# Key matching in the on-chip gather reads the turned keys straight from PSUM; the ScalarE copy, its buffer and its semaphore are removed

A Trainium2 kernel in raw Bass, reviewed for correctness before it was run.

## The reference

~~~python
import numpy as np
import jax
import jax.numpy as jnp
def _softmax(x, axis=-1):
    return jax.nn.softmax(x, axis=axis)
def _gelu(x):
    return jax.nn.gelu(x, approximate=True)
def _silu(x):
    return jax.nn.silu(x)
def _sigmoid(x):
    return jax.nn.sigmoid(x)
def _layernorm(x, axis=-1, eps=1e-05):
    m = jnp.mean(x, axis=axis, keepdims=True)
    v = jnp.var(x, axis=axis, keepdims=True)
    return (x - m) / jnp.sqrt(v + eps)
def _scatter_add(tgt, idx, src, axis=0):
    return tgt.at[idx].add(src)
def _segment_sum(src, seg, n):
    return jax.ops.segment_sum(src, seg, n)
kernel_name = 'mk_gnn_preln_d1_gnn_r8_2806d4'
def setup_inputs(seed: int=0):
    np.random.seed(seed)
    _w = jnp.asarray
    def _rec_inputs():
        import jax
        import jax.numpy as jnp
        _gk = jax.random.key(seed)
        x = -0.000202 + 1 * jax.random.normal(jax.random.fold_in(_gk, 1), (12500, 64), jnp.float32)
        src = jax.random.randint(jax.random.fold_in(_gk, 2), (400000,), 0, 12500, jnp.int32)
        dst = jax.random.randint(jax.random.fold_in(_gk, 3), (400000,), 0, 12500, jnp.int32)
        _o = jnp.argsort(dst, stable=True)
        src = src[_o]
        dst = dst[_o]
        return (x, src, dst)
    x, src, dst = _rec_inputs()
    def _L0_gnn_setup():
        import jax, jax.numpy as jnp
        import numpy as np
        N_NODES = 12500
        N_EDGES = 200000
        IN_CH = 64
        OUT_CH = 64
        key = jax.random.key(seed)
        k1, k2, k3, k4 = jax.random.split(key, 4)
        x = jax.random.normal(k1, (N_NODES, IN_CH), dtype=jnp.float32)
        edge_index = jax.random.randint(k2, (2, N_EDGES), 0, N_NODES, dtype=jnp.int64)
        W1 = jax.random.normal(k3, (2 * IN_CH, OUT_CH), dtype=jnp.float32) * (1.0 / np.sqrt(2 * IN_CH))
        b1 = jnp.zeros((OUT_CH,), dtype=jnp.float32)
        W2 = jax.random.normal(k4, (OUT_CH, OUT_CH), dtype=jnp.float32) * (1.0 / np.sqrt(OUT_CH))
        b2 = jnp.zeros((OUT_CH,), dtype=jnp.float32)
        return {'x': x, 'edge_index': edge_index, 'W1': W1, 'b1': b1, 'W2': W2, 'b2': b2}
    _L0_gnn_all = _L0_gnn_setup()
    _L0_gnn_in = {k: v for k, v in _L0_gnn_all.items() if k in ('W1', 'b1', 'W2', 'b2')}
    del _L0_gnn_all
    return {'x': x, 'src': src, 'dst': dst, 'L0_gnn_W1': _L0_gnn_in['W1'], 'L0_gnn_b1': _L0_gnn_in['b1'], 'L0_gnn_W2': _L0_gnn_in['W2'], 'L0_gnn_b2': _L0_gnn_in['b2']}
def reference(x, src, dst, L0_gnn_W1, L0_gnn_b1, L0_gnn_W2, L0_gnn_b2):
    import jax
    import jax.numpy as jnp
    def _L0_gnn_ref(x, edge_index, W1, b1, W2, b2):
        import jax, jax.numpy as jnp
        import numpy as np
        N_NODES = 12500
        N_EDGES = 200000
        IN_CH = 64
        OUT_CH = 64
        src = edge_index[0]
        dst = edge_index[1]
        x_i = x[dst]
        x_j = x[src]
        feat = jnp.concatenate([x_i, x_j - x_i], axis=-1)
        h = jnp.maximum(feat @ W1 + b1, 0.0) @ W2 + b2
        out = jax.ops.segment_max(h, dst, num_segments=x.shape[0])
        return jnp.where(jnp.isneginf(out), 0.0, out)
    edge_index = jnp.stack([src, dst])
    h = jnp.maximum(_layernorm(x, axis=-1), 0.0)
    x = x + _L0_gnn_ref(h, edge_index, L0_gnn_W1, L0_gnn_b1, L0_gnn_W2, L0_gnn_b2)
    return x
_drawn_inputs = setup_inputs
def setup_inputs(seed=0):
    import zlib
    import numpy as np
    out = dict(_drawn_inputs(seed))
    spreads = {'L0_gnn_b1': (0.0, 0.1), 'L0_gnn_b2': (0.0, 0.1)}
    factors = {}
    for name, (base, spread) in spreads.items():
        noise = np.random.default_rng([zlib.crc32(name.encode()), seed]).standard_normal(out[name].shape)
        drawn = base * np.exp(spread * noise) if base else spread * noise
        out[name] = jnp.asarray(drawn.astype(out[name].dtype))
    for name, factor in factors.items():
        out[name] = (out[name] * factor).astype(out[name].dtype)
    return out
~~~

## The kernel before

This version passed the check below.

Parts that the change does not touch are left out, as marked.

~~~python
from contextlib import ExitStack
import concourse.bass as bass
from concourse import mybir
F32 = mybir.dt.float32
BF16 = mybir.dt.bfloat16
FP16 = mybir.dt.float16
I32 = mybir.dt.int32
ALU = mybir.AluOpType
ACT = mybir.ActivationFunctionType
AX_X = mybir.AxisListType.X
FLT_MAX = 3.4028234663852886e38
EPS = 1e-5
P = 128
def edge_conv(nc, x, src, dst, W1, b1, W2, b2, out):
    N, C = x.shape
    E = src.shape[0]
    TILES = E // P
    CHUNK = 12
    RING = 26
    ITERS = TILES // (CHUNK * RING)
    CHUNKS = ITERS * RING
    TAIL = TILES - CHUNKS * CHUNK
    assert E == P * TILES and 0 < TAIL <= 8 and TAIL % 2 == 1
    W = CHUNK * C
    GROUP = 8
    GROUPS = (CHUNK + GROUP - 1) // GROUP
    NP = 125
    NJ = N // NP
    assert NP * NJ == N
    PIECES, PJ = 5, NJ // 5
    BLOCK = 320
    SAMPLES = E // BLOCK
    SCOLS = SAMPLES // NP
    assert SCOLS * NP == SAMPLES
    BLK_RING = 23
    BATCH = 10
    SEARCHES = NJ + 1
    AE_RING = 2
    KEEP = RING // 2
    SQUARES_AT, BLOCKS_AT = RING - 15, RING - 13
    assert RING % AE_RING == 0 and RING % 2 == 0 and BLK_RING * BLOCK <= 13 * W
    ZW, ZREP = 1250, 2
    ZEROS = TILES * C // (ZW * ZREP)
    OUT_OF_RANGE = float(1 << 22)
    OCTET = 8
    PAGES = -(-N // (OCTET * P))
    PARTS = 3
    QUARTER = 32
    assert N - (PAGES - 1) * OCTET * P <= OCTET * QUARTER and PARTS * QUARTER <= P
    KEYS_AHEAD, MATCH_AHEAD, PICK_AHEAD, CHOOSE_AHEAD = 4, 3, 2, 1
    FREE = 2
    GATHERED = CHUNK - 1
    PAGES_FIRST = PAGES // 2 + 1
    with ExitStack() as ctx:
        def sb(name, shape, dt=F32):
            return ctx.enter_context(nc.sbuf_tensor(name, shape, dt))
        def psum(name, shape, dt=F32):
            return ctx.enter_context(nc.psum_tensor(name, shape, dt))
        def sem(name):
            return ctx.enter_context(nc.semaphore(name))
        a_table = nc.dram_tensor("a_table", [N, C], F32).ap()
        b_table = nc.dram_tensor("b_table", [N, C], F32).ap()
        a_edges = nc.dram_tensor("a_edges", [E, C], F32).ap()
        states = nc.dram_tensor("states", [E, C], F32).ap()
# ... lines 65 to 115 left out
        diag = sb("diag", [P, 2, P])
        caps = sb("caps", [C, 2, P])
        carry = sb("carry", [C, P])
        carry_cap = sb("carry_cap", [C, P])
        head = sb("head", [P, C])
        head_new = sb("head_new", [P, C])
        page_i = sb("page_i", [P, PAGES], I32)
        ident_h = sb("ident_h", [P, P], FP16)
        ones_h = sb("ones_h", [P, P], FP16)
        page_keys = sb("page_keys", [P, PAGES], FP16)
        octets = sb("octets", [P, OCTET])
        key_bits = sb("key_bits", [P, 2, 2], I32)
        key_octet = sb("key_octet", [P, 2, 2])
        key_is = dst_all[:, 0:PAGES * P].bitcast(BF16).rearrange(
            "p (s g e) -> p s g e", s=2, e=P)
        behind = dst_all[:, PAGES * P:PAGES * P + 2 * P + OCTET * C + RING * OCTET]
        key_diag = behind[:, 0:P].bitcast(FP16).rearrange("p (s e) -> p s e", s=2)
        key_row = behind[:, P:2 * P].bitcast(FP16).rearrange("p (s e) -> p s e", s=2)
        masked = behind[:, 2 * P:2 * P + OCTET * C].bitcast(F32).rearrange(
            "p (o c) -> p o c", c=C)
        octet_is = behind[:, 2 * P + OCTET * C:].bitcast(F32).rearrange(
            "p (k o) -> p k o", o=OCTET)
        ps_t = psum("ps_t", [P, GROUPS, 512])
        ps_m = psum("ps_m", [P, GROUPS, 512])
        ps_s = psum("ps_s", [P, 512])
        ps_g = psum("ps_g", [P, 2, 512])
        ps_k = ps_s[:, 0:P]
        x_loaded = [sem(f"x_loaded{q}") for q in range(PIECES)]
        weights_loaded = sem("weights_loaded")
        w2_loaded = sem("w2_loaded")
        samples_loaded = sem("samples_loaded")
        dst_loaded = sem("dst_loaded")
        zero_row_set = sem("zero_row_set")
        zeros_stored = [sem(f"zeros_stored{s}") for s in range(2)]
        w2_cleared = sem("w2_cleared")
        pool_const = sem("pool_const")
        pool_step = sem("pool_step")
        pool_ranks = sem("pool_ranks")
        dve_step = sem("dve_step")
        fill_step = sem("fill_step")
        max_step = sem("max_step")
        consts_set = sem("consts_set")
# ... lines 158 to 195 left out
        state_stored = [sem(f"state_stored{s}") for s in range(2)]
        last_turned = sem("last_turned")
        carry_ready = sem("carry_ready")
        carry_turned = sem("carry_turned")
        head_loaded = sem("head_loaded")
        head_ready = sem("head_ready")
        head_stored = sem("head_stored")
        maxima_preset = sem("maxima_preset")
        maxima = [sem(f"maxima{g}") for g in range(NJ // BATCH)]
        x_again = sem("x_again")
        out_ready = sem("out_ready")
        out_stored = sem("out_stored")
        page_loaded = [sem(f"page_loaded{s}") for s in range(2)]
        page_part = sem("page_part")
        page_left = sem("page_left")
        table_ready = sem("table_ready")
        picks_set = sem("picks_set")
        keys_spread = sem("keys_spread")
        keys_turned = sem("keys_turned")
        keys_ready = sem("keys_ready")
        keys_matched = sem("keys_matched")
        picked = sem("picked")
        chosen = sem("chosen")
        bits_split = sem("bits_split")
        bits_converted = sem("bits_converted")
        octet_masked = sem("octet_masked")
        octets_marked = sem("octets_marked")
        x_nodes = x.rearrange("(p j) c -> p j c", p=NP)
        out_nodes = out.rearrange("(p j) c -> p j c", p=NP)
        a_nodes = a_table.rearrange("(p j) c -> p j c", p=NP)
        b_nodes = b_table.rearrange("(p j) c -> p j c", p=NP)
        src_lanes = src.rearrange("(p t) -> p t", p=P)
        dst_lanes = dst.rearrange("(p t) -> p t", p=P)
        dst_blocks = dst.rearrange("(b k) -> b k", k=BLOCK)
        a_lanes = a_edges.rearrange("(p t) c -> p (t c)", p=P)
# ... lines 231 to 239 left out
        def _(sp):
            for q in range(PIECES):
                sp.dma_start(xs[0:NP, q * PJ:(q + 1) * PJ, :],
                             x_nodes[:, q * PJ:(q + 1) * PJ, :]).then_inc(x_loaded[q], 16)
            sp.dma_start(b1_rows[0:NP, :], b1.rearrange("(o c) -> o c", o=1).to_broadcast((NP, C))
                         ).then_inc(weights_loaded, 16)
            sp.dma_start(b2_rows[0:NP, :], b2.rearrange("(o c) -> o c", o=1).to_broadcast((NP, C))
                         ).then_inc(weights_loaded, 16)
            sp.wait_ge(w2_cleared, 1)
            for h in range(2):
                sp.dma_start(w2_diag[h * C:(h + 1) * C, h, :], W2).then_inc(w2_loaded, 16)
            sp.dma_start(src_idx[:, :, :].rearrange("p r k -> p (r k)"),
                         src_lanes[:, 0:RING * CHUNK]).then_inc(src_first, 16)
            sp.dma_start(dst_all[:, 1:], dst_lanes).then_inc(dst_loaded, 16)
            zero_row = state[:, :, :].rearrange("p s w -> p (s w)")[:, 0:ZW].rearrange(
                "p (r w) -> p r w", r=1).to_broadcast((P, ZREP, ZW))
            sp.wait_ge(zero_row_set, 1)
            store_b = {9 + 2 * q: q for q in range(PIECES)}
            def clear(z, half, turn):
                if turn is not None:
                    sp.wait_ge(zeros_stored[half], turn)
                sp.dma_start(a_lanes[:, bass.ds(z * ZW * ZREP, ZW * ZREP)].rearrange("p (r w) -> p r w", w=ZW),
                             zero_row).then_inc(zeros_stored[half], 16)
            def load_page(g):
                if g == 0:
# ... lines 265 to 278 left out
            BUSY = 18
# ... lines 280 to 295 left out
            for half in range(2):
                sp.wait_ge(zeros_stored[half], 16 * ZEROS // 2)
            sp.wait_ge(a_scattered, 16 * NJ)
            sp.wait_ge(page_part, PAGES * PARTS)
            sp.wait_ge(bits_split, KEYS_AHEAD)
            def load_a(c, k, tiles=CHUNK):
                sp.wait_ge(a_free, c + 1)
# ... lines 303 to 318 left out
            load_a(CHUNKS, RING, TAIL)
            sp.wait_ge(picked, CHUNKS + PICK_AHEAD + FREE)
            sp.wait_ge(head_stored, 16)
            sp.dma_start(xs[0:NP, :, :], x_nodes).then_inc(x_again, 16)
# ... lines 323 to 328 left out
        def _(pool):
            nc.gpsimd.iota(rank_i[:, :], pattern=[[1, P + 1]], base=0, channel_multiplier=0).then_inc(pool_ranks, 1)
            nc.gpsimd.iota(page_i[:, :], pattern=[[P, PAGES]], base=0, channel_multiplier=1).then_inc(pool_ranks, 1)
            nc.gpsimd.iota(nid_i[0:NP, :], pattern=[[1, SEARCHES]], base=0, channel_multiplier=NJ).then_inc(pool_const, 1)
            nc.gpsimd.memset(ones[:, :], 1.0).then_inc(pool_step, 1)
            nc.gpsimd.memset(ident[:, :], 0.0).then_inc(pool_step, 1)
            nc.gpsimd.iota(lane_i[:, 0:1], pattern=[[0, 1]], base=-1, channel_multiplier=TILES).then_inc(pool_const, 1)
            pool.wait_ge(pool_step, 2)
# ... lines 337 to 359 left out
            for half in range(2):
                pool.wait_ge(zeros_stored[half], 16 * ZEROS // 2)
            def scatter_a(a, b):
                for j in range(a, b):
# ... lines 364 to 369 left out
            nc.gpsimd.indirect_dma_start(
                out=a_fill[:, AE_RING - 1, W - C:W], out_offset=None,
                in_=a_table, in_offset=at(dst_all[:, :], 1)).then_inc(fill_init, 16)
            scatter_a(BATCH, NJ)
            gather_chunk(RING - 1)
# ... lines 375 to 385 left out
            nc.gpsimd.indirect_dma_start(
                out=head[:, :], out_offset=None, in_=states, in_offset=at(lane_i, 1)).then_inc(head_loaded, 16)
            pool.wait_ge(head_ready, 1)
            nc.gpsimd.indirect_dma_start(
                out=states, out_offset=at(lane_i, 1), in_=head_new[:, :], in_offset=None).then_inc(head_stored, 16)
            pool.wait_ge(head_stored, 16)
            pool.wait_ge(maxima_preset, 1)
# ... lines 393 to 397 left out
        def _(act):
            act.dma_start(smp_i[0:NP, :], dst_blocks[:, 0:1].rearrange("(p m) o -> p (m o)", p=NP),
                          allow_slow_non_contiguous=True).then_inc(samples_loaded, 16)
            act.dma_start(dst_all[1:P, 0:1], dst_lanes[0:P - 1, TILES - 1:TILES],
                          allow_slow_non_contiguous=True).then_inc(dst_loaded, 16)
            for h in range(2):
                act.dma_start(w1_raw[h * C:(h + 1) * C, :, :],
# ... lines 405 to 425 left out
            def evacuate(g):
# ... lines 427 to 431 left out
                if g >= 1:
                    act.wait_ge(a_ready, g)
                    nc.scalar.activation(xs[0:NP, 4 * (g - 1):4 * g, :],
                                         ps_m[0:NP, (g - 1) % 2, :].rearrange("p (j w) -> p j w", j=4)[:, :, C:2 * C],
                                         ACT.Copy).then_inc(b_ready, 1)
            act.wait_ge(consts_set, 1)
            for q in range(PIECES):
# ... lines 439 to 443 left out
            for g in range(NJ // 4 + 1):
                evacuate(g)
                count_blocks(max(counted[0], 6 * PIECES + g - 2))
            count_blocks(SEARCHES)
            act.wait_ge(blk_used, SEARCHES)
            act.wait_ge(lane_idx_ready, 1)
            nc.scalar.activation(junk_act[:, 0:TILES], dst_all[:, 1:], ACT.Sign, scale=-1.0, bias=lane[:, 0:1],
                                 accum_out=lane[:, 1:2]).then_inc(first_count, 1)
            def flags(c, k, tiles=CHUNK):
                now = same[:, bass.ds(c * CHUNK, CHUNK)]
                nc.scalar.activation(keep[:, k % KEEP, 0, :], now, ACT.Relu)
                nc.scalar.activation(keep[:, k % KEEP, 1, :], now, ACT.Copy, scale=FLT_MAX).then_inc(keep_ready, 1)
            def spread_keys(c, k):
                act.wait_ge(bits_split, c + 1)
                act.wait_ge(octets_marked, c - 1 + FREE)
                nc.scalar.activation(key_octet[:, k % 2, :], key_bits[:, k % 2, :], ACT.Copy).then_inc(bits_converted, 1)
                act.wait_ge(bits_converted, c + 1)
                act.wait_ge(keys_turned, c - 1 + FREE)
                nc.scalar.activation(key_diag[:, k % 2, :], ident_h[:, :], ACT.Copy,
                                     scale=key_octet[:, k % 2, 0:1]).then_inc(keys_spread, 1)
            def mask(c, k):
                act.wait_ge(picked, c + 1 + FREE)
                act.wait_ge(octets_marked, c + 1 + FREE)
                act.wait_ge(chosen, c + FREE)
                for o in range(OCTET):
                    last = nc.scalar.activation(masked[:, o, :], ps_g[:, k % 2, o * C:(o + 1) * C], ACT.Copy,
                                                scale=octet_is[:, k % RING, o:o + 1])
                last.then_inc(octet_masked, 1)
            def copy_keys(c, k):
                act.wait_ge(keys_turned, c + 1 + FREE)
                act.wait_ge(keys_matched, c - 1 + FREE)
                nc.scalar.activation(key_row[:, k % 2, :], ps_k, ACT.Copy).then_inc(keys_ready, 1)
            def step(c, k, tiles=CHUNK):
                if tiles == CHUNK:
                    flags(c + 1, k + 1)
                    spread_keys(c + KEYS_AHEAD, k + KEYS_AHEAD)
                for g, n in groups(tiles):
                    act.wait_ge(z_turned, c * GROUPS + g + 1)
                    full = n // 2 * P
                    last = nc.scalar.activation(zt[:, g, 0:full], ps_t[:, g, 0:full], ACT.Relu)
                    if n % 2:
                        last = nc.scalar.activation(zt[0:C, g, full:full + P], ps_t[0:C, g, full:full + P], ACT.Relu)
                    last.then_inc(relu_done, 1)
                if tiles == CHUNK:
                    mask(c + CHOOSE_AHEAD, k + CHOOSE_AHEAD)
                    copy_keys(c + KEYS_AHEAD, k + KEYS_AHEAD)
                act.wait_ge(max_step, c * CHUNK + tiles + 1)
                act.dma_start(state_lanes[:, bass.ds(c * W, tiles * C)], state[:, k % 2, 0:tiles * C]
                              ).then_inc(state_stored[k % 2], 16)
            for g in range(PAGES):
                page_loads = g // 2 + 1
                if g == PAGES - 1:
                    page_loads += PARTS * (1 + (N % OCTET > 0)) - 1
                act.wait_ge(page_loaded[g % 2], 16 * page_loads)
                if g == 0:
                    act.wait_ge(b_stored, 16 * PIECES)
                for t in range(PARTS):
                    if t >= 1:
                        act.wait_ge(page_left, 1 + g * (PARTS - 1) + t)
                    nc.scalar.activation(table[:, g, t, :], page[:, g % 2, :], ACT.Copy).then_inc(page_part, 1)
            act.wait_ge(page_part, PAGES * PARTS)
            for t in range(1, PARTS):
                quarter = slice(t * QUARTER, (t + 1) * QUARTER)
                nc.scalar.activation(table[quarter, PAGES - 1, 0, :], table[quarter, PAGES - 1, t, :],
                                     ACT.Copy).then_inc(table_ready, 1)
            act.wait_ge(same_ready, 1)
            flags(0, 0)
            for half in range(2):
                act.sem_inc(state_stored[half], 16)
            act.sem_inc(keys_ready, 1)
            act.sem_inc(octet_masked, FREE)
            act.sem_inc(keys_spread, FREE)
            for c in range(-KEYS_AHEAD, 0):
                spread_keys(c + KEYS_AHEAD, c + KEYS_AHEAD)
                copy_keys(c + KEYS_AHEAD, c + KEYS_AHEAD)
            mask(0, 0)
            act.wait_ge(a_scattered, 16 * NJ)
            nc.scalar.activation(a_rows[0:NP, :, :], b2_rows[0:NP, :].rearrange("p (o c) -> p o c", o=1)
                                 .to_broadcast((NP, NJ, C)), ACT.Copy, scale=-1.0).then_inc(maxima_preset, 1)
            with act.Fori(0, ITERS) as i:
                for k in range(RING):
                    step(i * RING + k, k)
            step(CHUNKS, 0, TAIL)
            act.wait_ge(state_stored[0], 16 * (CHUNKS // 2 + 2))
            act.wait_ge(state_stored[1], 16 * (CHUNKS // 2 + 1))
        @block.tensor
        def _(pe):
            pe.wait_ge(samples_marked, 1)
            for m in range(SCOLS):
                nc.tensor.matmul(ps_s[0:NP, 0:SEARCHES], above[0:NP, m, 0:NP], ones_b[0:NP, :], start=m == 0, stop=False)
                last = nc.tensor.matmul(ps_s[0:NP, 0:SEARCHES], inside[0:NP, m, 0:NP], column[0:NP, m, :],
                                        start=False, stop=m == SCOLS - 1)
            last.then_inc(samples_counted, 1)
            pe.wait_ge(pool_const, 3)
            def turn_h(g):
                if 4 * g % PJ == 0:
                    pe.wait_ge(h_ready, 4 * g // PJ + 1)
                if g >= 2:
                    pe.wait_ge(ht_ready, g - 1)
                for a in range(2):
                    last = nc.tensor.transpose(ps_t[:, g % 2, a * NP:(a + 1) * NP],
                                               xs[0:NP, 4 * g + 2 * a:4 * g + 2 * a + 2, :].rearrange("p j c -> p (j c)"),
                                               ident[0:NP, 0:NP])
                last.then_inc(ht_ps, 1)
            def products(g):
                pe.wait_ge(ht_ready, g + 1)
                if g >= 2:
                    pe.wait_ge(a_ready, g - 1)
                    pe.wait_ge(b_ready, g - 1)
                for a in range(2):
                    last = nc.tensor.matmul(ps_m[0:NP, g % 2, a * 2 * P:(a + 1) * 2 * P], ht[:, g % 2, a * NP:(a + 1) * NP],
                                            w1_diag[:, :, :, :].rearrange("p h w n -> p (h w n)"), start=True, stop=True)
                last.then_inc(ab_ps, 1)
            pe.wait_ge(w1_ready, 4)
            for g in range(NJ // 4 + 1):
                if g < NJ // 4:
                    turn_h(g)
                if g >= 1:
                    products(g - 1)
            pe.wait_ge(blk_ready, 1)
            pe.wait_ge(diag_ready, 1)
            for f in range(2):
                last = nc.tensor.matmul(ps_s[0:C, f * P:(f + 1) * P], ones[:, 0:C], diag[:, f, :], start=True, stop=True)
            last.then_inc(caps_ps, 1)
            pe.wait_ge(w2_loaded, 32)
            pe.wait_ge(a_ready, NJ // 4)
            pe.wait_ge(b_ready, NJ // 4)
            w2_pair = w2_diag[:, :, :].rearrange("p h n -> p (h n)")
            def turn_keys(c, k):
                pe.wait_ge(keys_spread, c + 1 + FREE)
                pe.wait_ge(keys_ready, c + 1)
                nc.tensor.matmul(ps_k, ones_h[:, :], key_diag[:, k % 2, :], start=True, stop=True).then_inc(keys_turned, 1)
            def pick(c, k, pages):
                half = k % 2
                if pages[0] == 0:
                    pe.wait_ge(keys_matched, c + 1 + FREE)
                    pe.wait_ge(octet_masked, c - 1 + FREE)
                for g in pages:
                    for t in range(PARTS if g < PAGES - 1 else 1):
                        last = nc.tensor.matmul(ps_g[:, half, :], key_is[:, half, g, :], table[:, g, t, :],
                                                start=(g, t) == (0, 0), stop=g == PAGES - 1)
                if pages[-1] == PAGES - 1:
                    last.then_inc(picked, 1)
            def step(c, k, tiles=CHUNK):
                whole = tiles == CHUNK
                for g, n in groups(tiles):
                    pe.wait_ge(z_ready, c * GROUPS + g + 1)
                    for a, m in pairs(n):
                        t = g * GROUP + a
                        last = nc.tensor.transpose(ps_t[0:m * C, g, a * C:a * C + P],
                                                   rows[:, k, t * C:(t + m) * C], ident[:, :])
                    last.then_inc(z_turned, 1)
                if whole:
                    pick(c + PICK_AHEAD, k + PICK_AHEAD, range(PAGES_FIRST))
                for g, n in groups(tiles):
                    pe.wait_ge(relu_done, c * GROUPS + g + 1)
                    for a, m in pairs(n):
                        last = nc.tensor.matmul(ps_m[:, g, a * C:(a + m) * C], zt[0:m * C, g, a * C:a * C + P],
                                                w2_pair[0:m * C, 0:m * C], start=True, stop=True)
                    last.then_inc(messages, 1)
                if whole:
                    turn_keys(c + KEYS_AHEAD, k + KEYS_AHEAD)
                    pick(c + PICK_AHEAD, k + PICK_AHEAD, range(PAGES_FIRST, PAGES))
            pe.sem_inc(picked, FREE)
            pe.sem_inc(keys_turned, FREE)
            pe.wait_ge(table_ready, PARTS - 1)
            pe.wait_ge(caps_ready, 1)
            for c in range(-KEYS_AHEAD, 0):
                turn_keys(c + KEYS_AHEAD, c + KEYS_AHEAD)
                if c >= -PICK_AHEAD:
                    pick(c + PICK_AHEAD, c + PICK_AHEAD, range(PAGES))
            with pe.Fori(0, ITERS) as i:
                for k in range(RING):
                    step(i * RING + k, k)
            step(CHUNKS, 0, TAIL)
            pe.wait_ge(max_step, CHUNKS * CHUNK + TAIL + 1)
            nc.tensor.transpose(ps_s[0:C, P:2 * P], state[:, 0, (TAIL - 1) * C:TAIL * C], ident[:, :]).then_inc(last_turned, 1)
            pe.wait_ge(carry_ready, 1)
            nc.tensor.transpose(ps_s[:, 2 * P:2 * P + C], carry_cap[:, :], ident[0:C, 0:C]).then_inc(carry_turned, 1)
        @block.vector
        def _(dve):
            steps = [0]
            def link(instruction):
                steps[0] += 1
                instruction.then_inc(dve_step, 1)
                dve.wait_ge(dve_step, steps[0])
            nc.vector.memset(w2_diag[:, :, :], 0.0).then_inc(w2_cleared, 1)
            nc.vector.memset(state[:, :, :], 0.0).then_inc(zero_row_set, 1)
            nc.vector.memset(eps[:, :], EPS)
            nc.vector.memset(page[:, :, :], 0.0).then_inc(page_left, 1)
            link(nc.vector.memset(w1_diag[:, :, :, :], 0.0))
            nc.vector.memset(ones_b[:, :], 1.0)
            nc.vector.memset(same[:, TILES:], 0.0)
            nc.vector.memset(dst_all[0:1, 0:1], -1)
            nc.vector.memset(ones_h[:, :], 1.0)
            dve.wait_ge(pool_ranks, 2)
            link(nc.vector.tensor_copy(rank[:, :], rank_i[:, :]))
            link(nc.vector.tensor_scalar(base[:, :], rank[:, 0:P], float(NJ), None, ALU.mult))
            dve.wait_ge(samples_loaded, 16)
            link(nc.vector.tensor_copy(smp[0:NP, 0, :], smp_i[0:NP, :]))
            for m in range(SCOLS):
                last = nc.vector.tensor_scalar(above[0:NP, m, 0:NP], base[0:NP, 0:NP], smp[0:NP, 0, m:m + 1], None, ALU.is_gt)
            link(last)
            link(nc.vector.tensor_reduce(smp[0:NP, 1, :], above[0:NP, :, 0:NP], AX_X, ALU.add))
            link(nc.vector.tensor_scalar(smp[0:NP, 2, :], smp[0:NP, 1, :], -1.0, float(NP - 1), ALU.mult, ALU.add))
            link(nc.vector.scalar_tensor_tensor(smp[0:NP, 3, :], smp[0:NP, 2, :], -float(NJ), smp[0:NP, 0, :],
                                                ALU.mult, ALU.add))
            for m in range(SCOLS):
# ... lines 652 to 657 left out
            dve.wait_ge(samples_counted, 1)
            link(nc.vector.tensor_scalar(blk[0:NP, :], ps_s[0:NP, 0:SEARCHES], -1.0, 0.0, ALU.add, ALU.max))
            nc.vector.tensor_copy(blk_idx[0:NP, :], blk[0:NP, :]).then_inc(blk_ready, 1)
            dve.wait_ge(weights_loaded, 64)
            for h in range(2):
                half = slice(h * C, (h + 1) * C)
                nc.vector.tensor_tensor(w1_diag[half, h, 0, :], w1_raw[half, 0, :], w1_raw[half, 1, :],
                                        ALU.subtract).then_inc(w1_ready, 1)
                nc.vector.tensor_copy(w1_diag[half, h, 1, :], w1_raw[half, 1, :]).then_inc(w1_ready, 1)
            def piece(q):
                return xs[0:NP, q * PJ:(q + 1) * PJ, :]
# ... lines 669 to 689 left out
            def lanes():
                dve.wait_ge(dst_loaded, 32)
                nc.vector.tensor_scalar(lane[:, 0:1], dst_all[:, 1:2], 0.5, None, ALU.add).then_inc(lane_idx_ready, 1)
                link(nc.vector.tensor_tensor(same[:, 0:TILES], dst_all[:, 1:], dst_all[:, 0:TILES], ALU.is_equal))
                link(nc.vector.tensor_tensor(lane[:, 2:3], dst_all[:, 1:2], dst_all[:, TILES:TILES + 1], ALU.is_equal))
                link(nc.vector.tensor_tensor(lane[:, 3:4], lane[:, 2:3], same[:, 0:1], ALU.mult))
                dve.wait_ge(pool_const, 3)
                nc.vector.tensor_scalar(diag[:, 0, :], ident[:, :], same[:, 0:1], None, ALU.mult)
                nc.vector.tensor_scalar(diag[:, 1, :], ident[:, :], lane[:, 3:4], None, ALU.mult).then_inc(diag_ready, 1)
                dve.wait_ge(diag_ready, 1)
                nc.vector.tensor_scalar(same[:, 0:TILES], same[:, 0:TILES], 2.0, -1.0, ALU.mult, ALU.add).then_inc(same_ready, 1)
# ... lines 701 to 726 left out
            for t in range(1, PARTS):
                quarter = page_keys[t * QUARTER:(t + 1) * QUARTER, PAGES - 1:PAGES]
                nc.vector.tensor_scalar(quarter, quarter, -float(t * QUARTER), None, ALU.add)
            nc.vector.tensor_copy(octets[:, :], rank[:, 0:OCTET]).then_inc(picks_set, 1)
            for g in range(PAGES):
                for t in range(PARTS - 1):
# ... lines 733 to 735 left out
            for half in range(2):
                dve.wait_ge(zeros_stored[half], 16 * ZEROS // 2)
            nc.vector.memset(state[:, 1, W - C:W], -FLT_MAX).then_inc(a_free, AE_RING - 1)
            dve.wait_ge(fill_init, 16)
            dve.wait_ge(a_free, AE_RING - 1)
# ... lines 741 to 750 left out
            def fill(c, k, t):
# ... lines 752 to 757 left out
                if t == 1:
                    dve.sem_inc(a_free, 1)
                here = a_fill[:, slot, t * C:(t + 1) * C]
                nc.vector.scalar_tensor_tensor(here, before, keep[:, k % KEEP, 0, t:t + 1], here,
                                               ALU.mult, ALU.add).then_inc(fill_step, 1)
            def add(c, k, i, tiles=CHUNK):
                dve.wait_ge(fill_step, (c + 1) * CHUNK)
                if tiles == CHUNK:
                    dve.wait_ge(gathered[k], (i + 1) * 16 * GATHERED)
                    dve.wait_ge(chosen, c + 1 + FREE)
                else:
                    dve.wait_ge(gathered[k], (ITERS * GATHERED + tiles) * 16)
# ... lines 770 to 773 left out
            def maximum(c, k, t):
                half = k % 2
                g, r = divmod(t, GROUP)
                if r == 0:
                    dve.wait_ge(messages, c * GROUPS + g + 1)
                if t == 0:
                    before = state[:, 1 - half, W - C:W]
                else:
                    before = state[:, half, (t - 1) * C:t * C]
                dve.wait_ge(max_step, c * CHUNK + t + 1)
                nc.vector.scalar_tensor_tensor(state[:, half, t * C:(t + 1) * C], before,
                                               keep[:, k % KEEP, 1, t:t + 1], ps_m[:, g, r * C:(r + 1) * C],
                                               ALU.min, ALU.max).then_inc(max_step, 1)
            def split_src(c, k, i):
                column = src_idx[:, k, CHUNK - 1:CHUNK]
                dve.wait_ge(src_loaded[k // 2], (i + 1) * 32)
                dve.wait_ge(keys_spread, c - 1 + FREE)
                nc.vector.tensor_scalar(key_bits[:, k % 2, 0:1], column, 3, None, ALU.logical_shift_right)
                nc.vector.tensor_scalar(key_bits[:, k % 2, 1:2], column, OCTET - 1, None,
                                        ALU.bitwise_and).then_inc(bits_split, 1)
            def mark_octets(c, k):
                dve.wait_ge(bits_converted, c + 1)
                nc.vector.tensor_scalar(octet_is[:, k, :], octets[:, :], key_octet[:, k % 2, 1:2], None,
                                        ALU.is_equal).then_inc(octets_marked, 1)
            def match_keys(c, k):
                half = k % 2
                dve.wait_ge(keys_ready, c + 1 + 1)
                dve.wait_ge(picked, c - 1 + FREE)
                nc.vector.tensor_tensor(
                    key_is[:, half, :, :],
                    key_row[:, half, :].rearrange("p (o e) -> p o e", o=1).to_broadcast((P, PAGES, P)),
                    page_keys[:, :].rearrange("p (g o) -> p g o", o=1).to_broadcast((P, PAGES, P)),
                    ALU.is_equal).then_inc(keys_matched, 1)
            def choose(c, k):
                dve.wait_ge(octet_masked, c + 1 + FREE)
                nc.vector.tensor_reduce(rows[:, k, W - C:W], masked[:, :, :].rearrange("p o c -> p c o"),
                                        AX_X, ALU.add).then_inc(chosen, 1)
            def prepare_picks(c, k, i, match=True):
                def ahead(chunks):
                    return c + chunks, (k + chunks) % RING
                split_src(*ahead(KEYS_AHEAD), i + (k + KEYS_AHEAD) // RING)
                if match:
                    match_keys(*ahead(MATCH_AHEAD))
                mark_octets(*ahead(KEYS_AHEAD))
            for c in range(-KEYS_AHEAD, 0):
                prepare_picks(c, c, 0, match=c >= -MATCH_AHEAD)
            choose(0, 0)
            LEAD = 2
# ... lines 822 to 824 left out
            with dve.Fori(0, ITERS) as i:
                for k in range(RING):
# ... lines 827 to 829 left out
                    fill_ready(c + 1, (k + 1) % RING, i + (k + 1) // RING)
                    dve.wait_ge(state_stored[k % 2], (i * (RING // 2) + k // 2 + 1) * 16)
                    for t in range(CHUNK + LEAD):
                        if t == CHUNK - 2:
                            choose(c + CHOOSE_AHEAD, (k + CHOOSE_AHEAD) % RING)
                        if t < CHUNK:
                            fill(c + 1, (k + 1) % RING, t)
                        if t >= LEAD:
                            maximum(c, k, t - LEAD)
            add(CHUNKS, 0, ITERS, TAIL)
            dve.wait_ge(state_stored[0], (ITERS * (RING // 2) + 1) * 16)
            for t in range(TAIL):
                maximum(CHUNKS, 0, t)
            dve.wait_ge(last_turned, 1)
            nc.vector.memset(carry[:, 0:1], -FLT_MAX)
            link(nc.vector.tensor_tensor_scan(carry[:, 1:P], caps[:, 1, 0:P - 1], ps_s[0:C, P:2 * P - 1], -FLT_MAX,
                                              ALU.min, ALU.max))
            nc.vector.tensor_tensor(carry_cap[:, :], carry[:, :], caps[:, 0, :], ALU.min).then_inc(carry_ready, 1)
            dve.wait_ge(carry_turned, 1)
            dve.wait_ge(head_loaded, 16)
            nc.vector.tensor_tensor(head_new[:, :], head[:, :], ps_s[:, 2 * P:2 * P + C], ALU.max).then_inc(head_ready, 1)
            dve.wait_ge(x_again, 16)
            for g in range(NJ // BATCH):
                dve.wait_ge(maxima[g], 16 * BATCH)
                part = a_rows[0:NP, g * BATCH:(g + 1) * BATCH, :]
                link(nc.vector.tensor_tensor(part, part, b2_rows[0:NP, :].rearrange("p (o c) -> p o c", o=1)
                                             .to_broadcast((NP, BATCH, C)), ALU.add))
                nc.vector.tensor_tensor(part, part, xs[0:NP, g * BATCH:(g + 1) * BATCH, :], ALU.add).then_inc(out_ready, 1)
_INS = ["x", "src", "dst", "L0_gnn_W1", "L0_gnn_b1", "L0_gnn_W2", "L0_gnn_b2"]
def kernel(**inputs):
    import numpy as _np
    import concourse.bacc as _bacc
    from concourse import mybir as _mybir
    from concourse.bass_utils import run_bass_kernel_spmd as _run
    nc = _bacc.Bacc("TRN2", target_bir_lowering=False, num_devices=1)
    arrays, args = {}, []
    for name in _INS:
        a = _np.ascontiguousarray(inputs[name])
        arrays[f"in_{name}_dram"] = a
        args.append(nc.dram_tensor(f"in_{name}_dram", a.shape, _mybir.dt.from_np(a.dtype), kind="ExternalInput").ap())
    shape = arrays["in_x_dram"].shape
    args.append(nc.dram_tensor("out_dram", shape, _mybir.dt.float32, kind="ExternalOutput").ap())
# ... lines 872 to 875 left out
~~~

## The change

The broadcast keys that TensorE produces for the on-chip gather used to be copied by ScalarE into an SBUF row before VectorE compared them with `page_keys`. This version drops that copy and lets VectorE compare from PSUM. `ps_k` becomes two slots chosen by `k % 2`, so that TensorE can turn the next chunk's keys while the previous ones are matched. The carry transposes at the end move to later columns of `ps_s`, and the semaphore `keys_ready` goes away.

~~~diff
--- before.py
+++ after.py
@@ -127,20 +127,19 @@
         key_bits = sb("key_bits", [P, 2, 2], I32)
         key_octet = sb("key_octet", [P, 2, 2])
         key_is = dst_all[:, 0:PAGES * P].bitcast(BF16).rearrange(
             "p (s g e) -> p s g e", s=2, e=P)
-        behind = dst_all[:, PAGES * P:PAGES * P + 2 * P + OCTET * C + RING * OCTET]
+        behind = dst_all[:, PAGES * P:PAGES * P + P + OCTET * C + RING * OCTET]
         key_diag = behind[:, 0:P].bitcast(FP16).rearrange("p (s e) -> p s e", s=2)
-        key_row = behind[:, P:2 * P].bitcast(FP16).rearrange("p (s e) -> p s e", s=2)
-        masked = behind[:, 2 * P:2 * P + OCTET * C].bitcast(F32).rearrange(
+        masked = behind[:, P:P + OCTET * C].bitcast(F32).rearrange(
             "p (o c) -> p o c", c=C)
-        octet_is = behind[:, 2 * P + OCTET * C:].bitcast(F32).rearrange(
+        octet_is = behind[:, P + OCTET * C:].bitcast(F32).rearrange(
             "p (k o) -> p k o", o=OCTET)
         ps_t = psum("ps_t", [P, GROUPS, 512])
         ps_m = psum("ps_m", [P, GROUPS, 512])
         ps_s = psum("ps_s", [P, 512])
         ps_g = psum("ps_g", [P, 2, 512])
-        ps_k = ps_s[:, 0:P]
+        ps_k = ps_s[:, 0:2 * P].rearrange("p (s e) -> p s e", s=2)
         x_loaded = [sem(f"x_loaded{q}") for q in range(PIECES)]
         weights_loaded = sem("weights_loaded")
         w2_loaded = sem("w2_loaded")
         samples_loaded = sem("samples_loaded")
@@ -211,9 +210,8 @@
         table_ready = sem("table_ready")
         picks_set = sem("picks_set")
         keys_spread = sem("keys_spread")
         keys_turned = sem("keys_turned")
-        keys_ready = sem("keys_ready")
         keys_matched = sem("keys_matched")
         picked = sem("picked")
         chosen = sem("chosen")
         bits_split = sem("bits_split")
@@ -468,12 +466,8 @@
                 for o in range(OCTET):
                     last = nc.scalar.activation(masked[:, o, :], ps_g[:, k % 2, o * C:(o + 1) * C], ACT.Copy,
                                                 scale=octet_is[:, k % RING, o:o + 1])
                 last.then_inc(octet_masked, 1)
-            def copy_keys(c, k):
-                act.wait_ge(keys_turned, c + 1 + FREE)
-                act.wait_ge(keys_matched, c - 1 + FREE)
-                nc.scalar.activation(key_row[:, k % 2, :], ps_k, ACT.Copy).then_inc(keys_ready, 1)
             def step(c, k, tiles=CHUNK):
                 if tiles == CHUNK:
                     flags(c + 1, k + 1)
                     spread_keys(c + KEYS_AHEAD, k + KEYS_AHEAD)
@@ -485,9 +479,8 @@
                         last = nc.scalar.activation(zt[0:C, g, full:full + P], ps_t[0:C, g, full:full + P], ACT.Relu)
                     last.then_inc(relu_done, 1)
                 if tiles == CHUNK:
                     mask(c + CHOOSE_AHEAD, k + CHOOSE_AHEAD)
-                    copy_keys(c + KEYS_AHEAD, k + KEYS_AHEAD)
                 act.wait_ge(max_step, c * CHUNK + tiles + 1)
                 act.dma_start(state_lanes[:, bass.ds(c * W, tiles * C)], state[:, k % 2, 0:tiles * C]
                               ).then_inc(state_stored[k % 2], 16)
             for g in range(PAGES):
@@ -509,14 +502,12 @@
             act.wait_ge(same_ready, 1)
             flags(0, 0)
             for half in range(2):
                 act.sem_inc(state_stored[half], 16)
-            act.sem_inc(keys_ready, 1)
             act.sem_inc(octet_masked, FREE)
             act.sem_inc(keys_spread, FREE)
             for c in range(-KEYS_AHEAD, 0):
                 spread_keys(c + KEYS_AHEAD, c + KEYS_AHEAD)
-                copy_keys(c + KEYS_AHEAD, c + KEYS_AHEAD)
             mask(0, 0)
             act.wait_ge(a_scattered, 16 * NJ)
             nc.scalar.activation(a_rows[0:NP, :, :], b2_rows[0:NP, :].rearrange("p (o c) -> p o c", o=1)
                                  .to_broadcast((NP, NJ, C)), ACT.Copy, scale=-1.0).then_inc(maxima_preset, 1)
@@ -570,10 +561,10 @@
             pe.wait_ge(b_ready, NJ // 4)
             w2_pair = w2_diag[:, :, :].rearrange("p h n -> p (h n)")
             def turn_keys(c, k):
                 pe.wait_ge(keys_spread, c + 1 + FREE)
-                pe.wait_ge(keys_ready, c + 1)
-                nc.tensor.matmul(ps_k, ones_h[:, :], key_diag[:, k % 2, :], start=True, stop=True).then_inc(keys_turned, 1)
+                pe.wait_ge(keys_matched, c - 1 + FREE)
+                nc.tensor.matmul(ps_k[:, k % 2, :], ones_h[:, :], key_diag[:, k % 2, :], start=True, stop=True).then_inc(keys_turned, 1)
             def pick(c, k, pages):
                 half = k % 2
                 if pages[0] == 0:
                     pe.wait_ge(keys_matched, c + 1 + FREE)
@@ -616,11 +607,11 @@
                 for k in range(RING):
                     step(i * RING + k, k)
             step(CHUNKS, 0, TAIL)
             pe.wait_ge(max_step, CHUNKS * CHUNK + TAIL + 1)
-            nc.tensor.transpose(ps_s[0:C, P:2 * P], state[:, 0, (TAIL - 1) * C:TAIL * C], ident[:, :]).then_inc(last_turned, 1)
+            nc.tensor.transpose(ps_s[0:C, 2 * P:3 * P], state[:, 0, (TAIL - 1) * C:TAIL * C], ident[:, :]).then_inc(last_turned, 1)
             pe.wait_ge(carry_ready, 1)
-            nc.tensor.transpose(ps_s[:, 2 * P:2 * P + C], carry_cap[:, :], ident[0:C, 0:C]).then_inc(carry_turned, 1)
+            nc.tensor.transpose(ps_s[:, 3 * P:3 * P + C], carry_cap[:, :], ident[0:C, 0:C]).then_inc(carry_turned, 1)
         @block.vector
         def _(dve):
             steps = [0]
             def link(instruction):
@@ -796,13 +787,13 @@
                 nc.vector.tensor_scalar(octet_is[:, k, :], octets[:, :], key_octet[:, k % 2, 1:2], None,
                                         ALU.is_equal).then_inc(octets_marked, 1)
             def match_keys(c, k):
                 half = k % 2
-                dve.wait_ge(keys_ready, c + 1 + 1)
+                dve.wait_ge(keys_turned, c + 1 + FREE)
                 dve.wait_ge(picked, c - 1 + FREE)
                 nc.vector.tensor_tensor(
                     key_is[:, half, :, :],
-                    key_row[:, half, :].rearrange("p (o e) -> p o e", o=1).to_broadcast((P, PAGES, P)),
+                    ps_k[:, half, :].rearrange("p (o e) -> p o e", o=1).to_broadcast((P, PAGES, P)),
                     page_keys[:, :].rearrange("p (g o) -> p g o", o=1).to_broadcast((P, PAGES, P)),
                     ALU.is_equal).then_inc(keys_matched, 1)
             def choose(c, k):
                 dve.wait_ge(octet_masked, c + 1 + FREE)
@@ -841,14 +832,14 @@
             for t in range(TAIL):
                 maximum(CHUNKS, 0, t)
             dve.wait_ge(last_turned, 1)
             nc.vector.memset(carry[:, 0:1], -FLT_MAX)
-            link(nc.vector.tensor_tensor_scan(carry[:, 1:P], caps[:, 1, 0:P - 1], ps_s[0:C, P:2 * P - 1], -FLT_MAX,
+            link(nc.vector.tensor_tensor_scan(carry[:, 1:P], caps[:, 1, 0:P - 1], ps_s[0:C, 2 * P:3 * P - 1], -FLT_MAX,
                                               ALU.min, ALU.max))
             nc.vector.tensor_tensor(carry_cap[:, :], carry[:, :], caps[:, 0, :], ALU.min).then_inc(carry_ready, 1)
             dve.wait_ge(carry_turned, 1)
             dve.wait_ge(head_loaded, 16)
-            nc.vector.tensor_tensor(head_new[:, :], head[:, :], ps_s[:, 2 * P:2 * P + C], ALU.max).then_inc(head_ready, 1)
+            nc.vector.tensor_tensor(head_new[:, :], head[:, :], ps_s[:, 3 * P:3 * P + C], ALU.max).then_inc(head_ready, 1)
             dve.wait_ge(x_again, 16)
             for g in range(NJ // BATCH):
                 dve.wait_ge(maxima[g], 16 * BATCH)
                 part = a_rows[0:NP, g * BATCH:(g + 1) * BATCH, :]
~~~

## The check

The check is the build for the chip, then a run in the instruction-level simulator with its race detector on. The run must end, and the outputs must be finite and agree with the reference within bounds. The ways it can end:

A. it passes
B. a data race: two accesses to the same memory (SBUF, PSUM or DRAM) that nothing orders, a PSUM bank conflict among them
C. a semaphore race: a wait that different increments can meet, or an increment or clear that is not ordered with a wait and can change what the wait sees
D. deadlock or hang: instructions wait on each other for ever, whether the build finds the cycle, the simulator stops, or the run times out
E. NaN or inf turns up in an output or on the way
F. wrong values: finite, but they differ from the reference by more than the check allows
G. a read of memory that was never written or still holds another tile's data, or an access out of bounds
H. the build refuses the kernel: no space, an operand or instruction that the hardware rules do not allow, or a check of the builder such as low-precision accumulation
I. the chip stops the program with an error

## The review, before the run

**Least trusted: the two slots of `ps_k`.**
- `ps_s` is `psum("ps_s", [P, 512])`, which is 512 fp32 per partition, or one 2 KiB bank. `ps_k = ps_s[:, 0:2 * P].rearrange(...)` puts both slots in that bank, on the same 128 partitions.
- The other double buffers (`ps_t`, `ps_m`, `ps_g`) take 512 columns per slot, so each slot has its own bank.
- The Trainium skill's PSUM page says two engines on one bank and quadrant at once collide even at disjoint columns. The two slots therefore need the same ordering as one slot.

**What orders PE's write against VectorE's read.**
- `pick` waits `keys_matched, c + 1 + FREE` for match c, so the count starts at FREE = 2.
- `turn_keys(c)` waits `keys_matched, c - 1 + FREE`, which proves only that match c-2 is done. That protects the bytes of the same slot. Match c-1 reads the other slot of the same bank and is not covered.
- The old version was serial: `pe.wait_ge(keys_ready, c + 1)` held each matmul until ScalarE had read the previous result, and VectorE read SBUF.

**Prologue, with numbers.**
- VectorE runs split 0, mark 0, split 1, match 0, mark 1. Match 0 waits `keys_turned >= 3`, which is turn 0.
- `turn_keys(1)` waits `keys_spread >= 4` and `keys_matched >= 2`. The second is met by the preset.
- `keys_spread` reaches 4 after `spread_keys(1)`, which needs `bits_split >= 2`, `octets_marked >= 2` (preset) and `keys_turned >= 2` (preset). Split 1 is issued before match 0, so nothing in this chain needs match 0.
- Match 0 streams 13 × 128 = 1664 elements per partition, about 1.7 µs at one per cycle. Turn 1 needs only two short activations and a 128-column matmul. PE writes columns 128 to 255 while VectorE reads columns 0 to 127 of that bank.
- Turn 2 against match 1 and turn 3 against match 2 have the same gap.

**Steady state.** PE step c runs `turn_keys(c + 4)`; VectorE step c runs match c+3. An order could arise through `z_ready` if `add(c)` follows `prepare_picks`, but those lines are not shown. The prologue has no such link.

The file elsewhere orders two readers of one bank: `evacuate` has `act.wait_ge(a_ready, g)` before ScalarE reads its half of a `ps_m` bank that VectorE also reads.

**Checked and found safe.**
- Same-slot bytes: match c waits turn c, and turn c+2 waits match c. Parity survives the ring wrap because RING = 26 is even.
- Deadlock: `turn_keys(c + 4)` needs match c+2, which `pick(c + 2)` already awaited in that PE step. Match c+3 needs a matmul from the previous PE step. The prologue also completes: match 2 needs pick 0, which follows turn 2 on PE.
- Semaphore counts: each chunk adds one to `keys_turned` and one to `keys_matched`, each from one engine. No use of `keys_ready` remains in the lines shown.
- `key_diag` reuse: `spread_keys(c)` still waits for turn c-2.
- Layout: `behind` ends at 1664 + 848 = 2512, inside the 3126 columns implied by `dst_all[:, 1:]` holding TILES = 3125. `masked` and `octet_is` still do not overlap.
- Carry: columns 256 to 383 and 384 to 447 fit in the bank. PE waits for the final `max_step`, after the last match, and `last_turned`, `carry_ready` and `carry_turned` order the rest.
- Caps: `pe.wait_ge(caps_ready, 1)` precedes the first turn.
- Operands: `tensor_tensor` takes one PSUM input and one SBUF input, which is allowed. Its output is in SBUF.
- Numerics: keys are at most 1562, exact in fp16 and fp32, so equality is unchanged.
- Initialisation: each matmul uses `start=True` and writes all 128 partitions of its slot before the match.

The remaining way to pass is a detector that compares bytes only and ignores banks.

Chances: A 16%, B 75%, C 2%, D 2%, E 1%, F 1%, G 1%, H 1%, I 1%.
Forecast: B

## The result

The version failed with a data race.

~~~text
PsumBankConflict: PSUM bank conflict (core 0): PE WRITE(ps_s) and the earlier DVE READ(ps_s) both use PSUM bank 4, partitions 0-31, and nothing orders them: the earlier instruction is DVE instruction #163 and engine PE is only synchronized with DVE instructions through #162. Two engines may not access one 2048-byte PSUM bank within the same 32-partition quadrant at the same time, reads included and whether or not their bytes overlap (here partitions 0-127 on DVE and 0-127 on PE): the bank is one single-ported RAM per partition and the hardware does not arbitrate. On trn2 the NEFF runs to completion and NRT reports TRAINIUM_NC_ERROR_TYPE_PSUM_COLLISION (NRT_EXEC_COMPLETED_WITH_ERR, code 1004), a colliding read can return corrupted data and a colliding Activation or DVE write is mostly dropped; measured for every pairing of a PE write, an Activation read or write and a DVE read or write in one block, clean across quadrants and across banks. Order the two with a semaphore wait, or put them on different banks. (neuron-cc's scheduler fences such pairs, in a pass concourse does not run; Tile serializes the accesses to each PSUM bank.)
Prior Instruction I-7790 : DVE TensorTensor wait:S[picked]>=1 out=[dt.bfloat16@dst_all_set:[[6252, 128], [1, 1664]]] in=[dt.float32@ps_s_set:[[512, 128], [0, 13], [1, 128]], dt.float16@page_keys_set:[[13, 128], [1, 13], [0, 128]]] op=AluOpType.is_equal  update:S[keys_matched]++1
Current Instruction I-5662 :  PE Matmult wait:S[keys_matched]>=2 out=[dt.float32@ps_s_set+128:[[512, 128], [1, 128]]] in=[dt.float16@dst_all_set+3456:[[6252, 128], [1, 128]], dt.float16@ones_h_set:[[128, 128], [1, 128]]] start_tensor_calc=True stop_tensor_calc=True tile_size=(128, 128) tile_position=(0, 0)  update:S[keys_turned]++1
~~~

## The repair

A later version passed the same check. Against the failing version:

~~~diff
--- before.py
+++ after.py
@@ -132,19 +132,20 @@
         key_diag = behind[:, 0:P].bitcast(FP16).rearrange("p (s e) -> p s e", s=2)
         masked = behind[:, P:P + OCTET * C].bitcast(F32).rearrange(
             "p (o c) -> p o c", c=C)
         octet_is = behind[:, P + OCTET * C:].bitcast(F32).rearrange(
             "p (k o) -> p k o", o=OCTET)
         ps_t = psum("ps_t", [P, GROUPS, 512])
         ps_m = psum("ps_m", [P, GROUPS, 512])
         ps_s = psum("ps_s", [P, 512])
         ps_g = psum("ps_g", [P, 2, 512])
-        ps_k = ps_s[:, 0:2 * P].rearrange("p (s e) -> p s e", s=2)
+        ps_x = psum("ps_x", [P, 512])
+        ps_k = [ps_s[:, 0:P], ps_x[:, 0:P]]
         x_loaded = [sem(f"x_loaded{q}") for q in range(PIECES)]
         weights_loaded = sem("weights_loaded")
         w2_loaded = sem("w2_loaded")
         samples_loaded = sem("samples_loaded")
         dst_loaded = sem("dst_loaded")
         zero_row_set = sem("zero_row_set")
         zeros_stored = [sem(f"zeros_stored{s}") for s in range(2)]
         w2_cleared = sem("w2_cleared")
         pool_const = sem("pool_const")
@@ -557,19 +558,19 @@
                 last = nc.tensor.matmul(ps_s[0:C, f * P:(f + 1) * P], ones[:, 0:C], diag[:, f, :], start=True, stop=True)
             last.then_inc(caps_ps, 1)
             pe.wait_ge(w2_loaded, 32)
             pe.wait_ge(a_ready, NJ // 4)
             pe.wait_ge(b_ready, NJ // 4)
             w2_pair = w2_diag[:, :, :].rearrange("p h n -> p (h n)")
             def turn_keys(c, k):
                 pe.wait_ge(keys_spread, c + 1 + FREE)
                 pe.wait_ge(keys_matched, c - 1 + FREE)
-                nc.tensor.matmul(ps_k[:, k % 2, :], ones_h[:, :], key_diag[:, k % 2, :], start=True, stop=True).then_inc(keys_turned, 1)
+                nc.tensor.matmul(ps_k[k % 2], ones_h[:, :], key_diag[:, k % 2, :], start=True, stop=True).then_inc(keys_turned, 1)
             def pick(c, k, pages):
                 half = k % 2
                 if pages[0] == 0:
                     pe.wait_ge(keys_matched, c + 1 + FREE)
                     pe.wait_ge(octet_masked, c - 1 + FREE)
                 for g in pages:
                     for t in range(PARTS if g < PAGES - 1 else 1):
                         last = nc.tensor.matmul(ps_g[:, half, :], key_is[:, half, g, :], table[:, g, t, :],
                                                 start=(g, t) == (0, 0), stop=g == PAGES - 1)
@@ -602,21 +603,21 @@
             for c in range(-KEYS_AHEAD, 0):
                 turn_keys(c + KEYS_AHEAD, c + KEYS_AHEAD)
                 if c >= -PICK_AHEAD:
                     pick(c + PICK_AHEAD, c + PICK_AHEAD, range(PAGES))
             with pe.Fori(0, ITERS) as i:
                 for k in range(RING):
                     step(i * RING + k, k)
             step(CHUNKS, 0, TAIL)
             pe.wait_ge(max_step, CHUNKS * CHUNK + TAIL + 1)
-            nc.tensor.transpose(ps_s[0:C, 2 * P:3 * P], state[:, 0, (TAIL - 1) * C:TAIL * C], ident[:, :]).then_inc(last_turned, 1)
+            nc.tensor.transpose(ps_s[0:C, P:2 * P], state[:, 0, (TAIL - 1) * C:TAIL * C], ident[:, :]).then_inc(last_turned, 1)
             pe.wait_ge(carry_ready, 1)
-            nc.tensor.transpose(ps_s[:, 3 * P:3 * P + C], carry_cap[:, :], ident[0:C, 0:C]).then_inc(carry_turned, 1)
+            nc.tensor.transpose(ps_s[:, 2 * P:2 * P + C], carry_cap[:, :], ident[0:C, 0:C]).then_inc(carry_turned, 1)
         @block.vector
         def _(dve):
             steps = [0]
             def link(instruction):
                 steps[0] += 1
                 instruction.then_inc(dve_step, 1)
                 dve.wait_ge(dve_step, steps[0])
             nc.vector.memset(w2_diag[:, :, :], 0.0).then_inc(w2_cleared, 1)
             nc.vector.memset(state[:, :, :], 0.0).then_inc(zero_row_set, 1)
@@ -786,19 +787,19 @@
                 dve.wait_ge(bits_converted, c + 1)
                 nc.vector.tensor_scalar(octet_is[:, k, :], octets[:, :], key_octet[:, k % 2, 1:2], None,
                                         ALU.is_equal).then_inc(octets_marked, 1)
             def match_keys(c, k):
                 half = k % 2
                 dve.wait_ge(keys_turned, c + 1 + FREE)
                 dve.wait_ge(picked, c - 1 + FREE)
                 nc.vector.tensor_tensor(
                     key_is[:, half, :, :],
-                    ps_k[:, half, :].rearrange("p (o e) -> p o e", o=1).to_broadcast((P, PAGES, P)),
+                    ps_k[half].rearrange("p (o e) -> p o e", o=1).to_broadcast((P, PAGES, P)),
                     page_keys[:, :].rearrange("p (g o) -> p g o", o=1).to_broadcast((P, PAGES, P)),
                     ALU.is_equal).then_inc(keys_matched, 1)
             def choose(c, k):
                 dve.wait_ge(octet_masked, c + 1 + FREE)
                 nc.vector.tensor_reduce(rows[:, k, W - C:W], masked[:, :, :].rearrange("p o c -> p c o"),
                                         AX_X, ALU.add).then_inc(chosen, 1)
             def prepare_picks(c, k, i, match=True):
                 def ahead(chunks):
                     return c + chunks, (k + chunks) % RING
@@ -827,24 +828,24 @@
                             fill(c + 1, (k + 1) % RING, t)
                         if t >= LEAD:
                             maximum(c, k, t - LEAD)
             add(CHUNKS, 0, ITERS, TAIL)
             dve.wait_ge(state_stored[0], (ITERS * (RING // 2) + 1) * 16)
             for t in range(TAIL):
                 maximum(CHUNKS, 0, t)
             dve.wait_ge(last_turned, 1)
             nc.vector.memset(carry[:, 0:1], -FLT_MAX)
-            link(nc.vector.tensor_tensor_scan(carry[:, 1:P], caps[:, 1, 0:P - 1], ps_s[0:C, 2 * P:3 * P - 1], -FLT_MAX,
+            link(nc.vector.tensor_tensor_scan(carry[:, 1:P], caps[:, 1, 0:P - 1], ps_s[0:C, P:2 * P - 1], -FLT_MAX,
                                               ALU.min, ALU.max))
             nc.vector.tensor_tensor(carry_cap[:, :], carry[:, :], caps[:, 0, :], ALU.min).then_inc(carry_ready, 1)
             dve.wait_ge(carry_turned, 1)
             dve.wait_ge(head_loaded, 16)
-            nc.vector.tensor_tensor(head_new[:, :], head[:, :], ps_s[:, 3 * P:3 * P + C], ALU.max).then_inc(head_ready, 1)
+            nc.vector.tensor_tensor(head_new[:, :], head[:, :], ps_s[:, 2 * P:2 * P + C], ALU.max).then_inc(head_ready, 1)
             dve.wait_ge(x_again, 16)
             for g in range(NJ // BATCH):
                 dve.wait_ge(maxima[g], 16 * BATCH)
                 part = a_rows[0:NP, g * BATCH:(g + 1) * BATCH, :]
                 link(nc.vector.tensor_tensor(part, part, b2_rows[0:NP, :].rearrange("p (o c) -> p o c", o=1)
                                              .to_broadcast((NP, BATCH, C)), ALU.add))
                 nc.vector.tensor_tensor(part, part, xs[0:NP, g * BATCH:(g + 1) * BATCH, :], ALU.add).then_inc(out_ready, 1)
 _INS = ["x", "src", "dst", "L0_gnn_W1", "L0_gnn_b1", "L0_gnn_W2", "L0_gnn_b2"]
 def kernel(**inputs):
~~~

## Which parts matter

Each of these was run through the same check:

- only the part of the repair at lines 566 to 566 (from `nc.tensor.matmul(ps_k[:, k % 2, :], ones_h[:, :], key_diag[:, k % 2, :`) of the failing version: was refused by the build ("AssertionError: matmul output partition dimension mismatch: expected 128 (lhsT free dimension), but got 2 /   line 863, in kernel: edge_conv(nc, *args) /   line 520, in edge_conv: @block.tensor")
- only the part of the repair at lines 795 to 795 (from `ps_k[:, half, :].rearrange("p (o e) -> p o e", o=1).to_broadcast((P, P`) of the failing version: was refused by the build ("ValueError: Cannot broadcast partition dimension for SBTensorHandle or PSumTensorHandle /   line 614, in edge_conv: @block.vector /   line 810, in _: prepare_picks(c, c, 0, match=c >= -MATCH_AHEAD)")
- the repair without its part at lines 141 to 141 (from `ps_k = ps_s[:, 0:2 * P].rearrange("p (s e) -> p s e", s=2)`) of the failing version: was refused by the build ("AssertionError: matmul output partition dimension mismatch: expected 128 (lhsT free dimension), but got 2 /   line 863, in kernel: edge_conv(nc, *args) /   line 520, in edge_conv: @block.tensor")
- the repair without its part at lines 611 to 613 (from `nc.tensor.transpose(ps_s[0:C, 2 * P:3 * P], state[:, 0, (TAIL - 1) * C`) of the failing version: read memory that it had not written, or went out of bounds ("RuntimeError: Attempt to read data for psum tensor ps_s (id: 3) accessed memory that's partially uninitialized")
- the repair without its part at lines 836 to 836 (from `link(nc.vector.tensor_tensor_scan(carry[:, 1:P], caps[:, 1, 0:P - 1], `) of the failing version: read memory that it had not written, or went out of bounds ("RuntimeError: Attempt to read data for psum tensor ps_s (id: 3) accessed memory that's uninitialized")
- the repair without its part at lines 841 to 841 (from `nc.vector.tensor_tensor(head_new[:, :], head[:, :], ps_s[:, 3 * P:3 * `) of the failing version: read memory that it had not written, or went out of bounds ("RuntimeError: Attempt to read data for psum tensor ps_s (id: 3) accessed memory that's uninitialized")

## Why

**The fault.** The failing version sets `ps_k = ps_s[:, 0:2 * P].rearrange("p (s e) -> p s e", s=2)`. `ps_s` is 512 fp32 per partition, one bank, so both key slots share one bank on all 128 partitions. The waits between turns and matches are written per slot. `turn_keys` has `pe.wait_ge(keys_matched, c - 1 + FREE)`, which covers match c-2 and leaves match c-1 open, although match c-1 now reads that bank on VectorE.

**Placing the message.**
- The earlier instruction is the `is_equal` with `wait:S[picked]>=1`. `match_keys` waits `picked, c - 1 + FREE` with FREE = 2, so c = 0. Its input starts at column 0 of `ps_s`, slot 0.
- The later one is the matmul with `wait:S[keys_matched]>=2`. From c - 1 + 2 = 2, c = 1. Its output is `ps_s_set+128`, slot 1.
- Both lie in the prologue.

**Order of events.** In the trip c = -3, VectorE issues split 1, match 0, mark 1. `spread_keys(1)` on ScalarE waits `bits_split` >= 2, which split 1 meets. Turn 1 waits for that spread and for `keys_matched` >= 2. `pick` counts match 0 as bringing `keys_matched` to 3, so 2 is the starting count; the line presetting it is left out above. PE therefore knows of VectorE work up to split 1, the last code before match 0. That fits "only synchronized with DVE instructions through #162" with the match as #163.

**Why the old version passed here.** `pe.wait_ge(keys_ready, c + 1)`, with a preset of 1, held turn c until ScalarE had copied turn c-1 out. VectorE read `key_row` in SBUF. Removing the copy changed the reader of the bank, and the new wait allows one match more in flight than the old one allowed copies.

**The repair.** `ps_x = psum("ps_x", [P, 512])` and `ps_k = [ps_s[:, 0:P], ps_x[:, 0:P]]` give each slot its own bank. `ps_t`, `ps_m`, `ps_s` and `ps_g` take 2 + 2 + 1 + 2 = 7 banks, so this one is the eighth. Consecutive turns and matches now use different banks. Of the matches before match c, turn c shares a bank with match c-2 and older ones of its parity, which the unchanged wait covers. This cures the race; it does not silence the check.

**Parts.** The uses at lines 566 and 795 only follow the new type of `ps_k`. Either alone, or the repair without line 141, is refused by the build, because `ps_k[k % 2]` or `ps_k[half]` on the old view indexes partitions ("but got 2"; for line 795 alone, "Cannot broadcast partition dimension"). No run tests the bank split in another spelling.

The carry edits move columns back and have no part in the race. They must move together:
- Without 611–613, the head read of all 128 partitions at columns 256–319 finds only the first 64 written by the transpose: "partially uninitialized".
- Without 836 or 841, the read goes to columns nothing had written by then.

These three runs keep both banks and fail on a read of `ps_s` that fits the carry code at the end, with no bank conflict reported.

**Not settled.**
- Whether the shifted carry columns, left as a set, would pass beside the two banks: not run.
- Whether waiting `keys_matched, c + FREE` in one bank would pass, at the price of serialising: not run.
- Whether the main loop raced too: the order of `prepare_picks` and `add` there is left out, and the run stopped in the prologue.

## On a chip

Yes, if the two overlap in time: the Trainium skill's PSUM page measures a TensorE write against a VectorE read in one bank and quadrant as `PSUM_COLLISION`, disjoint columns included, with status 1004 and mostly wrong data in the colliding read. Wrong keys here could mark the wrong table rows. The overlap is likely, since match 0 streams 1664 elements per partition while turn 1 waits on nothing from it, but it was not measured on a chip.

## The review in hindsight

The forecast was right. The step that decided it: "The two slots therefore need the same ordering as one slot", followed by "Match c-1 reads the other slot of the same bank and is not covered." The review then took the first pair, turn 1 against match 0, and walked every wait that turn 1 has, finding that split 1 is issued before match 0 and that `keys_matched >= 2` is already met. The tool names that same pair, with the same columns.

It also separated the prologue, where the race can be shown from printed lines and the preset counts they imply, from the main loop, where it depends on lines left out, and said so.

One supporting remark is weaker than it reads: the comparison with `evacuate` needs VectorE to read the same `ps_m` bank and to raise `a_ready` there, and those lines are left out above. The forecast does not rest on it.

## What to carry to other kernels

When a PSUM buffer is split into two slots, check that each slot has its own 2 KiB bank: two engines on one bank and quadrant need an order between them even when their columns differ. When the slots share a bank, a wait of the form "two chunks back" protects the slot, not the bank. When an evacuating copy is removed, list again which engine reads the bank and for how long, and walk the first pair of consecutive slots through the prologue with the preset counts.
